# A change to a kernel

A Trainium2 kernel in Tile for eight cores. Each change is traced through the code before it is run; then its result is given, and at the end why.

## The inputs

From the reference program:

~~~python
kernel_name = 'mk_adaln_d1_jaxref_r4_0bc225'
~~~

The reference program's inputs, by name, type and shape, before any split over the cores:

~~~text
L0_attn_x: bfloat16 [8, 2048, 256]
L0_attn_w_qkv: bfloat16 [256, 1536]
L0_attn_b_qkv: bfloat16 [1536]
L0_attn_w_fc: bfloat16 [512, 256]
L0_attn_b_fc: bfloat16 [256]
L0_attn_gamma: bfloat16 [256]
L0_attn_beta: bfloat16 [256]
L0_ffn_W_r: bfloat16 [256, 256]
L0_ffn_W_k: bfloat16 [256, 256]
L0_ffn_W_v: bfloat16 [256, 256]
L0_ffn_mu_r: bfloat16 [256]
L0_ffn_mu_k: bfloat16 [256]
L0_c: bfloat16 [8, 256]
L0_wmod: bfloat16 [256, 1536]
~~~

## The kernel

This version passes the check below.

~~~python
import concourse.bass as bass
from concourse import mybir
from concourse.libnrt import PhysicalAddress, get_dma_mask_from_physical, logical_to_physical_core_id
BF = mybir.dt.bfloat16
F32 = mybir.dt.float32
A = mybir.ActivationFunctionType
O = mybir.AluOpType
AX = mybir.AxisListType
ET = mybir.EngineType
ALL = ("core_a", "core_b", "hbm")
NP = 8
NARM = 512
DL = 0.25
def input_shard_spec():
    return {"L0_attn_x": (ALL, None, None), "L0_c": (ALL, None)}
def kernel(tc, ins, outs):
    nc = tc.nc
    V, S, G, PE = nc.vector, nc.scalar, nc.gpsimd, nc.tensor
    out = outs[0]
    x = ins["L0_attn_x"]
    xv = x[0].rearrange("(b j p) d -> b p j d", p=128, j=2)
    xq = x[0].rearrange("(q j p) d -> q p j d", p=128, j=4)
    ov = out.rearrange("b (u j p) d -> u p b j d", p=128, j=2)
    with tc.sbuf_pool(name="cst", bufs=1) as cst, tc.sbuf_pool(name="wk", bufs=3) as wk, \
            tc.sbuf_pool(name="wk6", bufs=6) as wk6, \
            tc.psum_pool(name="ps", bufs=1) as ps:
        def C(shape, dt, name):
            return cst.tile(shape, dt, name=name)
        def P(shape, dt, name, tag, bufs):
            return ps.tile(shape, dt, name=name, tag=tag, bufs=bufs)
        X = [C([128, 4, 256], BF, f"X{q}") for q in range(4)]
        XH = [C([128, 2, 258], BF, f"XH{b}") for b in range(8)]
        XB = [C([128, 2, 256], BF, f"XB{b}") for b in range(8)]
        XT = [C([128, 2, 512], BF, f"XT{q}") for q in range(4)]
        H = [C([128, 2, 2 + 256], BF, f"H{u}") for u in range(NP)]
        every = [C([128, 7, 2, 256], BF, f"ev{u}") for u in range(NP)]
        mine = [C([128, 2, 256], BF, f"mine{u}") for u in range(NP)]
        row = lambda n: ins[n].rearrange("(o n) -> o n", o=1)
        nc.sync.dma_start(out=X[0][:, 0:2], in_=xv[0])
        nc.sync.dma_start(out=X[0][:, 2:4], in_=xv[1])
        for q in range(1, 4):
            nc.sync.dma_start(out=X[q][:], in_=xq[q])
        crow = C([1, 256], BF, "crow")
        S.dma_start(out=crow[:], in_=ins["L0_c"][:, :])
        brow = C([1, 1536], BF, "brow")
        S.dma_start(out=brow[:], in_=row("L0_attn_b_qkv"))
        bfc = C([1, 256], BF, "bfc")
        S.dma_start(out=bfc[:], in_=row("L0_attn_b_fc"))
        wm = ins["L0_wmod"].rearrange("(k p) n -> p k n", p=128)
        wmA = C([128, 2, 512], BF, "wmA")
        nc.sync.dma_start(out=wmA[:], in_=wm[:, :, 0:512])
        wqkv = C([128, 2, 1536], BF, "wqkv")
        nc.sync.dma_start(out=wqkv[:], in_=ins["L0_attn_w_qkv"].rearrange("(k p) n -> p k n", p=128))
        wmB = C([128, 2, 1024], BF, "wmB")
        nc.sync.dma_start(out=wmB[:], in_=wm[:, :, 512:1536])
        wfc = C([128, 4, 256], BF, "wfc")
        nc.sync.dma_start(out=wfc[:], in_=ins["L0_attn_w_fc"].rearrange("(k p) n -> p k n", p=128))
        gbb = C([128, 2, 256], BF, "gbb")
        for i, n in enumerate(("L0_attn_gamma", "L0_attn_beta")):
            nc.sync.dma_start(out=gbb[:, i, :], in_=row(n).broadcast_to([128, 256]))
        mu_rows = C([1, 2, 256], BF, "mu_rows")
        nc.sync.dma_start(out=mu_rows[:, 0, :], in_=row("L0_ffn_mu_r"))
        nc.sync.dma_start(out=mu_rows[:, 1, :], in_=row("L0_ffn_mu_k"))
        wf = []
        for n in ("W_r", "W_k", "W_v"):
            t = C([128, 2, 256], BF, n)
            nc.sync.dma_start(out=t[:], in_=ins[f"L0_ffn_{n}"].rearrange("(k p) n -> p k n", p=128))
            wf.append(t)
        man = tc.manual_schedule(engines={ET.PE, ET.Activation, ET.DVE, ET.Pool})
        man.__enter__()
        ones = C([128, 512], BF, "ones")
        V.memset(ones[:], 1.0)
        hcol = C([128, 4], BF, "hcol")
        V.memset(hcol[:, 0:1], 0.5)
        V.memset(hcol[:, 1:2], -1.0 / 256)
        V.memset(hcol[:, 2:3], 1.0 / (256 * DL))
        mhalf = C([128, 2], F32, "mhalf")
        V.memset(mhalf[:], -0.5)
        for b in range(8):
            V.memset(XH[b][:, :, 256:258], 1.0)
        V.memset(H[0][:, :, 0:2], 0.0)
        ident = C([128, 128], BF, "ident")
        G.memset(ident[:], 0.0)
        G.affine_select(out=ident[:], in_=ident[:], pattern=[[-1, 128]], compare_op=O.not_equal,
                        fill=1.0, base=0, channel_multiplier=1)
        bqb, bkb = C([33, 512], BF, "bqb"), C([33, 512], BF, "bkb")
        G.memset(bqb[:], 0.0)
        G.memset(bkb[:], 0.0)
        ab = C([128, 4, 128], BF, "ab")
        V.memset(ab[:], 0.0)
        jrow = C([128, 2], F32, "jrow")
        S.activation(jrow[:], mhalf[:], A.Tanh)
        def fill(n, tag="pt"):
            w = P([128, 512], F32, "fill", tag, 2)
            for _ in range(n):
                PE.matmul(w[:], ones[:, 0:128], ones[:], start=True, stop=True)
        gp = [P([128, 512], F32, f"g{k}", "pa", 2) for k in range(2)]
        sts = [C([128, 2, 6], F32, f"st{b}") for b in range(8)]
        mvs = [C([128, 2, 2], F32, f"mv{b}") for b in range(8)]
        ves = [C([128, 2], F32, f"ve{b}") for b in range(8)]
        nms = [C([128, 2], F32, f"nm{b}") for b in range(8)]
        rss = [C([128, 2], F32, f"rs{b}") for b in range(8)]
        nbs = [C([128, 2], F32, f"nb{b}") for b in range(8)]
        def xt(t):
            return X[t // 4][:, t % 4, :]
        def bn(t):
            V.bn_stats(sts[t // 2][:, t % 2, :], xt(t))
        def ag(b):
            for j in range(2):
                V.bn_aggr(mvs[b][:, j, :], sts[b][:, j, :])
        def vn(b):
            V.tensor_scalar(ves[b][:], mvs[b][:, :, 1], 1e-5, None, O.add)
            V.tensor_scalar(nms[b][:], mvs[b][:, :, 0], -1.0, None, O.mult)
            G.tensor_tensor(rss[b][:], ves[b][:], mhalf[:], O.pow)
            if b != 6:
                G.tensor_tensor(nbs[b][:], nms[b][:], rss[b][:], O.mult)
        def apply_act(t):
            b, j = t // 2, t % 2
            S.activation(XH[b][:, j, 0:256], xt(t), A.Identity, bias=nbs[b][:, j:j + 1], scale=rss[b][:, j:j + 1])
        def apply_dve(t):
            b, j = t // 2, t % 2
            V.tensor_scalar(XH[b][:, j, 0:256], xt(t), mvs[b][:, j, 0:1], rss[b][:, j:j + 1], O.subtract, O.mult)
        def gram(t):
            b, j = t // 2, t % 2
            for k in range(2):
                PE.matmul(gp[k][:, k * 128:257], XH[b][:, j, k * 128:(k + 1) * 128], XH[b][:, j, k * 128:257], start=t == 0, stop=t == 15)
        def xtr(q, tag="pt"):
            r = []
            for k in range(2):
                tp = P([128, 512], BF, "tpx", tag, 2)
                for j in range(4):
                    PE.transpose(tp[:, j * 128:(j + 1) * 128], XH[2 * q + j // 2][:, j % 2, k * 128:(k + 1) * 128], ident[:])
                r.append(tp)
            return r
        def xev(q, r, eng):
            for k in range(2):
                if eng[k] == "a":
                    S.activation(XT[q][:, k, :], r[k][:], A.Copy, bias=DL)
                else:
                    V.tensor_scalar(XT[q][:, k, :], r[k][:], DL, None, O.add)
        fill(9)
        ccol = P([128, 2], F32, "ccol", "pv", 1)
        for k in range(2):
            PE.matmul(ccol[:, k:k + 1], crow[:, k * 128:(k + 1) * 128], hcol[0:1, 0:1], start=True, stop=True)
        fill(1)
        th = C([128, 2], F32, "thc")
        sl = C([128, 2], F32, "sl")
        shl = C([128, 2, 4], BF, "shl")
        mc = C([128, 4], F32, "mc")
        ca1 = C([128, 2], F32, "ca1")
        sahl = C([128, 2, 4], BF, "sahl")
        S.activation(th[:], ccol[:], A.Tanh)
        bn(0)
        bn(1)
        ag(0)
        bn(2)
        vn(0)
        bn(3)
        ag(1)
        apply_act(0)
        apply_act(1)
        bn(4)
        vn(1)
        bn(5)
        V.scalar_tensor_tensor(sl[:], th[:], 1.0, ccol[:], O.add, O.mult)
        ag(2)
        V.tensor_copy(shl[:, :, 0], sl[:])
        bn(6)
        V.tensor_tensor(shl[:, :, 1], sl[:], shl[:, :, 0], O.subtract)
        V.tensor_scalar(shl[:, :, 2], shl[:, :, 0], -DL, None, O.mult)
        vn(2)
        bn(7)
        ag(3)
        for t in range(2, 6):
            apply_act(t)
        gram(0)
        fill(1)
        gram(1)
        fill(1)
        gram(2)
        fill(1)
        gram(3)
        mcp = P([128, 4, 2], F32, "mcp", "pv", 1)
        for a in range(4):
            for k in range(2):
                PE.matmul(mcp[:, a, :], wmA[:, k, a * 128:(a + 1) * 128], shl[:, k, 0:2], start=k == 0, stop=k == 1)
        bn(8)
        vn(3)
        bn(9)
        ag(4)
        V.tensor_reduce(mc[:], mcp[:], AX.X, O.add)
        bn(10)
        vn(4)
        V.tensor_scalar(ca1[:], mc[:, 2:4], 1.0, None, O.add)
        V.tensor_copy(sahl[:, :, 0], mc[:, 0:2])
        bn(11)
        ag(5)
        V.tensor_tensor(sahl[:, :, 1], mc[:, 0:2], sahl[:, :, 0], O.subtract)
        V.scalar_tensor_tensor(sahl[:, :, 2], ca1[:], -DL, mc[:, 0:2], O.mult, O.add)
        V.tensor_scalar(sahl[:, :, 2], sahl[:, :, 2], 1.0 / (256 * DL), None, O.mult)
        bn(12)
        vn(5)
        bn(13)
        ag(6)
        wkp, wqd, wvd = C([128, 2, 512], BF, "wkp"), C([128, 2, 512], BF, "wqd"), C([128, 2, 512], BF, "wvd")
        def wscale(dst, off, k):
            V.tensor_scalar(dst[:, k, :], wqkv[:, k, off:off + 512], ca1[:, k:k + 1], None, O.mult)
        bn(14)
        vn(6)
        bn(15)
        ag(7)
        vn(7)
        wscale(wkp, 512, 0)
        wscale(wkp, 512, 1)
        apply_dve(12)
        apply_dve(13)
        wscale(wqd, 0, 0)
        wscale(wqd, 0, 1)
        apply_dve(15)
        wscale(wvd, 1024, 0)
        wscale(wvd, 1024, 1)
        for t in range(6, 12):
            apply_act(t)
        apply_act(14)
        bqf, bkf = C([1, 512], F32, "bqf"), C([1, 512], F32, "bkf")
        bps = [P([128, 512], F32, nm, "pk", 2) for nm in ("bq", "bk")]
        gz = P([128, 2, 256], F32, "gz", "pr", 1)
        work = []
        for w, off in ((0, 0), (1, 512)):
            work.append(lambda w=w, off=off: PE.matmul(bps[w][:], ones[0:1, 0:128], brow[:, off:off + 512], start=True, stop=False))
            for k in range(2):
                for h in range(2):
                    work.append(lambda w=w, off=off, k=k, h=h: PE.matmul(bps[w][:], sahl[:, k, h:h + 1].broadcast_to([128, 128]),
                                                                        wqkv[:, k, off:off + 512], start=False, stop=k == 1 and h == 1))
        for i, o in ((0, 0), (1, 768)):
            for n in range(4):
                k, h = n // 2, n % 2
                work.append(lambda i=i, o=o, n=n, k=k, h=h: PE.matmul(gz[:, i, :], shl[:, k, h:h + 1].broadcast_to([128, 128]),
                                                                     wmB[:, k, o:o + 256], start=n == 0, stop=n == 3))
        for t in range(4, 16):
            gram(t)
            if t < 8:
                fill(1)
            elif t < 13:
                for _ in range(2):
                    work.pop(0)()
            elif t == 13:
                while work:
                    work.pop(0)()
        S.activation(bqb[32:33, :], bps[0][32:33, :], A.Copy)
        fill(2)
        gabs, gsg = C([128, 2, 256], F32, "gabs"), C([128, 2, 256], F32, "gsg")
        g2 = C([128, 2, 256], F32, "g2")
        gs = C([128, 2, 258], BF, "gs")
        wfm = C([128, 4], F32, "wfm")
        jk4 = C([128, 256], BF, "jk4")
        wfcc = C([128, 4, 256], BF, "wfcc")
        for p in range(3):
            V.tensor_scalar(jk4[:], wfc[:, p, :], 1.0 / 256, 0.0, O.mult, O.add, accum_out=wfm[:, p:p + 1])
        S.activation(bqf[:], bps[0][0:1, :], A.Copy)
        V.tensor_copy(gs[:, 0, 0:257], gp[0][:, 0:257])
        S.activation(gs[:, 1, 128:257], gp[1][:, 128:257], A.Copy)
        S.activation(gabs[:, 0, :], gz[:, 0, :], A.Abs, scale=2.0)
        tb = P([128, 128], BF, "tb", "pt", 2)
        PE.transpose(tb[:], gs[:, 0, 128:256], ident[:])
        V.tensor_copy(gs[:, 1, 0:128], tb[:])
        V.tensor_scalar(gsg[:], gz[:], 0.0, 0.5, O.is_ge, O.subtract)
        tsb = C([128, 2, 512], BF, "tsb")
        tz = {}
        for m in (1, 0):
            t = tz[m] = P([128, 512], F32, "tz", "pt", 2)
            for k in range(2):
                PE.matmul(t[:], gs[:, k, m * 128:(m + 1) * 128], wkp[:, k, :], start=k == 0, stop=k == 1)
        rws = []
        for w in (wqd, wkp):
            rw = P([128, 512], F32, "rw", "pa", 2)
            for k in range(2):
                PE.matmul(rw[:], gs[:, k, 256:257].broadcast_to([128, 128]), w[:, k, :], start=k == 0, stop=k == 1)
            rws.append(rw)
        S.activation(tsb[:, 1, :], tz[1][:], A.Copy)
        V.tensor_copy(tsb[:, 0, :], tz[0][:])
        S.activation(bkb[0:1, :], bps[1][0:1, :], A.Copy)
        V.tensor_copy(bqb[0:1, :], rws[0][0:1, :])
        S.activation(bkb[32:33, :], rws[1][32:33, :], A.Copy)
        S.activation(bkf[:], bps[1][0:1, :], A.Copy, scale=2048.0)
        V.scalar_tensor_tensor(g2[:, 0, :], gabs[:, 0, :], 0.5, gsg[:, 0, :], O.max, O.mult)
        V.tensor_scalar(jk4[:], wfc[:, 3, :], 1.0 / 256, 0.0, O.mult, O.add, accum_out=wfm[:, 3:4])
        for p in range(4):
            V.tensor_scalar(wfcc[:, p, :], wfc[:, p, :], wfm[:, p:p + 1], None, O.subtract)
        S.activation(gabs[:, 1, :], gz[:, 1, :], A.Abs, scale=2.0)
        gg, gbeta = C([128, 256], BF, "gg"), C([128, 256], BF, "gbeta")
        G.tensor_tensor(gbeta[:], gbb[:, 1, :], g2[:, 0, :], O.mult)
        G.tensor_tensor(gg[:], gbb[:, 0, :], g2[:, 0, :], O.mult)
        def xb(b):
            for j in range(2):
                G.tensor_tensor(XB[b][:, j, :], xt(2 * b + j), gbeta[:], O.add)
        for b in range(4):
            xb(b)
        bvp = P([128, 4], F32, "bvp", "pr", 1)
        for p in range(4):
            c = slice(1024 + p * 128, 1024 + (p + 1) * 128)
            PE.matmul(bvp[:, p:p + 1], brow[:, c], hcol[0:1, 2:3], start=True, stop=False)
            for k in range(2):
                PE.matmul(bvp[:, p:p + 1], wqkv[:, k, c], sahl[:, k, 2:3], start=False, stop=k == 1)
        scp = P([128, 4, 64], F32, "scp", "pv", 1)
        hs = [(p, h, slice(p * 128 + h * 64, p * 128 + h * 64 + 64), scp[h * 64:h * 64 + 64, p, :]) for p in range(4) for h in range(2)]
        for p, h, c, o in hs:
            for k in range(2):
                PE.matmul(o, wqd[:, k, c], tsb[:, k, c], start=p == 0 and k == 0, stop=False)
        for p, h, c, o in hs:
            PE.matmul(o, bqb[:, c], bkb[:, c], start=False, stop=False)
        for p, h, c, o in hs:
            PE.matmul(o, bqf[:, c], bkf[:, c], start=False, stop=p == 3)
        tv = []
        for h2 in range(2):
            t = P([128, 2, 256], BF, "tv", "pt", 2)
            for i in range(2):
                p = 2 * h2 + i
                for k in range(2):
                    PE.transpose(t[:, i, k * 128:(k + 1) * 128], wvd[:, k, p * 128:(p + 1) * 128], ident[:])
            tv.append(t)
        rr = P([128, 256], F32, "rr", "pa", 2)
        PE.matmul(rr[:], ones[0:1, 0:128], bfc[:], start=True, stop=False)
        for k in range(2):
            PE.matmul(rr[:], shl[:, k, 0:1].broadcast_to([128, 128]), wmA[:, k, 0:256], start=False, stop=False)
            PE.matmul(rr[:], shl[:, k, 2:3].broadcast_to([128, 128]), wmA[:, k, 256:512], start=False, stop=k == 1)
        r0 = xtr(0, "pk")
        mup = P([128, 8], F32, "mup", "pr", 1)
        for a in range(2):
            for k in range(2):
                PE.matmul(mup[:, 2 * a + k:2 * a + k + 1], mu_rows[:, a, k * 128:(k + 1) * 128], ones[0:1, 0:1], start=True, stop=True)
        fill(4, "pa")
        mq = C([128, 4], F32, "mq")
        cb1 = C([128, 2], F32, "cb1")
        mu, mu1 = C([128, 4], F32, "mu"), C([128, 4], F32, "mu1")
        wrc, wrp = C([128, 2, 256], BF, "wrc"), C([128, 2, 256], BF, "wrp")
        wkc, wkpv = C([128, 2, 256], BF, "wkc"), C([128, 2, 256], BF, "wkpv")
        wvf = C([128, 2, 256], BF, "wvf")
        def ffn_t(a):
            t = P([128, 2, 256], BF, "tpf", "pt", 2)
            for k in range(2):
                for m in range(2):
                    PE.transpose(t[:, k, m * 128:(m + 1) * 128], wf[a][:, m, k * 128:(k + 1) * 128], ident[:])
            return t
        mx, ex = C([128, 4], F32, "mx"), C([128, 4, 64], F32, "ex")
        sm, rec = C([128, 4], F32, "sm"), C([128, 4], F32, "rec")
        V.tensor_reduce(mx[:], scp[:], AX.X, O.max)
        V.tensor_tensor(ex[:], scp[:], mx[:].unsqueeze(2).broadcast_to([128, 4, 64]), O.subtract)
        S.activation(ex[:], ex[:], A.Exp, scale=0.125)
        bvs = C([128, 4], F32, "bvs")
        V.tensor_copy(bvs[:], bvp[:])
        wvt = C([128, 4, 256], BF, "wvt")
        V.tensor_scalar(wvt[:, 0, :], tv[0][:, 0, :], bvs[:, 0:1], None, O.add)
        for p in (2, 3):
            S.activation(wvt[:, p, :], tv[1][:, p - 2, :], A.Identity, bias=bvs[:, p:p + 1])
        V.tensor_reduce(sm[:], ex[:], AX.X, O.add)
        V.reciprocal(rec[:], sm[:])
        for h in range(2):
            r = slice(h * 64, h * 64 + 64)
            V.tensor_tensor(ab[r, :, r], ex[r], rec[r].unsqueeze(2).broadcast_to([64, 4, 64]), O.mult)
        V.tensor_scalar(wvt[:, 1, :], tv[0][:, 1, :], bvs[:, 1:2], None, O.add)
        rsum, rneg = C([128, 1], F32, "rsum"), C([128, 2], F32, "rneg")
        rrs = C([128, 256], F32, "rrs")
        S.activation(rrs[:], rr[:], A.Copy, scale=1.0 / (256 * DL), accum_out=rsum[:])
        xev(0, r0, "aa")
        dic = C([128, 2, 256], F32, "dic")
        vts = C([128, 4, 256], BF, "vts")
        vps = []
        for h2 in range(2):
            vp = P([128, 2, 256], F32, "vp", "pk", 2)
            for i in range(2):
                PE.matmul(vp[:, i, :], ab[:, 2 * h2 + i, :], wvt[:, 2 * h2 + i, :], start=True, stop=True)
            vps.append(vp)
        V.tensor_scalar(rneg[:], ca1[:], rsum[:], -1.0 / 256, O.add, O.mult)
        V.tensor_copy(vts[:, 0:2, :], vps[0][:])
        S.activation(vts[:, 2:4, :], vps[1][:], A.Copy)
        for k in range(2):
            V.tensor_scalar(dic[:, k, :], rrs[:], rneg[:, k:k + 1], None, O.add)
        for k in range(2):
            V.scalar_tensor_tensor(dic[:, k, k * 128:(k + 1) * 128], ident[:], ca1[:, k:k + 1],
                                   dic[:, k, k * 128:(k + 1) * 128], O.mult, O.add)
        V.tensor_copy(mu[:], mup[:, 0:4])
        V.tensor_scalar(mu1[:], mup[:, 0:4], -1.0, 1.0, O.mult, O.add)
        tk = ffn_t(1)
        tr_ = ffn_t(0)
        for k in range(2):
            S.activation(wkc[:, k, :], tk[:, k, :], A.Copy, scale=mu[:, 2 + k:3 + k])
        for k in range(2):
            S.activation(wrc[:, k, :], tr_[:, k, :], A.Copy, scale=mu[:, k:k + 1])
        msb = C([128, 2, 256], BF, "msb")
        mps = []
        for k in range(2):
            mp = P([128, 256], F32, "mp", "pk", 2)
            for p in range(4):
                PE.matmul(mp[:], vts[:, p, k * 128:(k + 1) * 128], wfcc[:, p, :], start=p == 0, stop=p == 3)
            mps.append(mp)
        mcq = P([128, 4, 2], F32, "mcq", "pv", 1)
        for a in range(4):
            for k in range(2):
                PE.matmul(mcq[:, a, :], wmB[:, k, 256 + a * 128:256 + (a + 1) * 128], shl[:, k, 0:2], start=k == 0, stop=k == 1)
        fill(1, "pa")
        for k in range(2):
            V.tensor_tensor(msb[:, k, :], mps[k][:], dic[:, k, :], O.add)
        V.tensor_reduce(mq[:], mcq[:], AX.X, O.add)
        sb_c = mq[:, 0:2]
        for k in range(2):
            V.tensor_scalar(wkpv[:, k, :], tk[:, k, :], mu1[:, 2 + k:3 + k], None, O.mult)
        V.tensor_scalar(cb1[:], mq[:, 2:4], 1.0, None, O.add)
        for k in range(2):
            V.tensor_scalar(wrp[:, k, :], tr_[:, k, :], mu1[:, k:k + 1], None, O.mult)
        V.scalar_tensor_tensor(g2[:, 1, :], gabs[:, 1, :], 0.5, gsg[:, 1, :], O.max, O.mult)
        def ffn_v():
            t = ffn_t(2)
            for k in range(2):
                V.scalar_tensor_tensor(wvf[:, k, :], t[:, k, :], 0.5, g2[:, 1, :], O.mult, O.mult)
        x1s, pks, prs, kas, ths, pys, r1s, mv2s, r2s = {}, {}, {}, {}, {}, {}, {}, {}, {}
        def stA_pe(u):
            q, j0 = u // 2, 2 * (u % 2)
            py = pys[u] = P([128, 2, 256], F32, "py", "pa", 2)
            for i in range(2):
                for k in range(2):
                    PE.matmul(py[:, i, :], XT[q][:, k, (j0 + i) * 128:(j0 + i + 1) * 128], msb[:, k, :], start=k == 0, stop=k == 1)
        def stA(u):
            ss = wk.tile([128, 2], F32, name="ss")
            jk = wk.tile([128, 256], BF, name="jk")
            for i in range(2):
                S.activation(jk[:], pys[u][:, i, :], A.Square, scale=1.0 / 16, accum_out=ss[:, i:i + 1])
            return ss
        def stA_eps(u, ss):
            v1 = wk.tile([128, 2], F32, name="v1")
            r1 = r1s[u] = wk.tile([128, 2], F32, name="r1")
            V.tensor_scalar(v1[:], ss[:], 1e-6, None, O.add)
            G.tensor_tensor(r1[:], v1[:], mhalf[:], O.pow)
        def stB(u):
            py, r1 = pys.pop(u), r1s.pop(u)
            t1 = wk.tile([128, 2, 256], BF, name="t1")
            for i in range(2):
                V.scalar_tensor_tensor(t1[:, i, :], py[:, i, :], r1[:, i:i + 1], gg[:], O.mult, O.mult)
            x1 = x1s[u] = wk6.tile([128, 2, 256], BF, name="x1")
            V.tensor_tensor(x1[:], t1[:], XB[u][:], O.add)
            st = wk.tile([128, 2, 6], F32, name="st2")
            mv = mv2s[u] = wk.tile([128, 2, 2], F32, name="mv2")
            for i in range(2):
                V.bn_stats(st[:, i, :], x1[:, i, :])
            for i in range(2):
                V.bn_aggr(mv[:, i, :], st[:, i, :])
            v2 = wk.tile([128, 2], F32, name="v2")
            r2 = r2s[u] = wk.tile([128, 2], F32, name="r2")
            nm = wk.tile([128, 1], F32, name="nm2")
            nb = wk.tile([128, 1], F32, name="nb2")
            V.tensor_scalar(v2[:], mv[:, :, 1], 1e-5, None, O.add)
            V.tensor_scalar(nm[:], mv[:, 1, 0:1], -1.0, None, O.mult)
            G.tensor_tensor(r2[:], v2[:], mhalf[:], O.pow)
            G.tensor_tensor(nb[:], nm[:], r2[:, 1:2], O.mult)
            return nb
        n2s, pts = {}, {}
        def stC_n2(u, nb):
            n2 = n2s[u] = wk.tile([128, 2, 256], BF, name="n2")
            mv, r2, x1 = mv2s.pop(u), r2s.pop(u), x1s[u]
            V.tensor_scalar(n2[:, 0, :], x1[:, 0, :], mv[:, 0, 0:1], r2[:, 0:1], O.subtract, O.mult)
            S.activation(n2[:, 1, :], x1[:, 1, :], A.Identity, bias=nb[:], scale=r2[:, 1:2])
        def stC_tr(u):
            n2 = n2s.pop(u)
            pt = P([128, 2, 256], BF, "pth", "pt", 2)
            for i in range(2):
                for k in range(2):
                    PE.transpose(pt[:, k, i * 128:(i + 1) * 128], n2[:, i, k * 128:(k + 1) * 128], ident[:])
            for k in range(2):
                S.activation(H[u][:, k, 2:258], pt[:, k, :], A.Identity, bias=sb_c[:, k:k + 1], scale=cb1[:, k:k + 1])
            if u + 1 < NP:
                G.tensor_copy(H[u + 1][:, :, 1:2], H[u][:, :, 257:258])
        def stD_k(u):
            pk = P([128, 2, 256], F32, "pk", "pk", 2)
            for d in range(2):
                n = 0
                for k in range(2):
                    for w, sh in ((wkpv, 1), (wkc, 0)):
                        PE.matmul(pk[:, d, :], w[:, k, d * 128:(d + 1) * 128], H[u][:, k, 2 - sh:258 - sh], start=n == 0, stop=n == 3)
                        n += 1
            kr = wk.tile([128, 2, 256], BF, name="kr")
            S.activation(kr[:], pk[:], A.Relu)
            return kr
        def stD_sq(u, kr):
            ka = kas[u] = wk.tile([128, 2, 256], BF, name="ka")
            G.tensor_tensor(ka[:], kr[:], kr[:], O.mult)
        def stD_r(u):
            pr = P([128, 2, 256], F32, "pr", "pr", 1)
            for i in range(2):
                n = 0
                for k in range(2):
                    for w, sh in ((wrp, 1), (wrc, 0)):
                        a = 2 + i * 128 - sh
                        PE.matmul(pr[:, i, :], H[u][:, k, a:a + 128], w[:, k, :], start=n == 0, stop=n == 3)
                        n += 1
            th = ths[u] = wk.tile([128, 2, 256], BF, name="th")
            S.activation(th[:], pr[:], A.Tanh, scale=0.5)
        def stE_pe(u):
            ka = kas.pop(u)
            pv = P([128, 2, 256], F32, "pv", "pv", 1)
            for i in range(2):
                for k in range(2):
                    PE.matmul(pv[:, i, :], ka[:, k, i * 128:(i + 1) * 128], wvf[:, k, :], start=k == 0, stop=k == 1)
            return pv
        def stE(u, pv):
            pd = wk.tile([128, 2, 256], BF, name="pd")
            V.scalar_tensor_tensor(pd[:], ths.pop(u)[:], 1.0, pv[:], O.add, O.mult)
            V.tensor_tensor(mine[u][:], pd[:], x1s.pop(u)[:], O.add)
        with tc.collective(replica_groups=[list(range(8))], shared_outs=[t[:] for t in every], sems=NP,
                           alternate_barrier_sems=True) as cc:
            def send(u):
                for arm in tc.SwitchCoreId([ET.Pool, ET.SP], n=NARM):
                    r = arm.logical % 8
                    if r == 0:
                        cc.wait_entry_barrier(synchronizes=[every[u][:]])
                        cc.wait_inc(cc.sems[u], 3 * 16 + 4 * 8, acquire=[every[u][:]])
                        nc.sync.dma_start(out=ov[u][:, 0], in_=mine[u][:])
                        for i in range(2):
                            nc.sync.dma_start(out=ov[u][:, 1:8, i], in_=every[u][:, :, i])
                    else:
                        root = logical_to_physical_core_id(arm.logical - r, arm.node_id_4, trn_type="TRN2")
                        pa = PhysicalAddress.from_phys(root, node_id=arm.node_id_4)
                        mask = get_dma_mask_from_physical(arm.pa.phys, root)
                        cc.remote_dma(every[u][:, r - 1], mine[u][:], remote_sem=cc.sems[u], pid=pa.pnc,
                                      routing_id=pa.rid, dma_engine_mask=mask)
            for i in range(NP + 3):
                a, b, d, e = i, i - 1, i - 2, i - 3
                if a < NP:
                    stA_pe(a)
                    ss = stA(a)
                if 0 <= b < NP:
                    nb = stB(b)
                if a < NP:
                    stA_eps(a, ss)
                if e >= 0:
                    pv = stE_pe(e)
                if 0 <= d < NP:
                    kr = stD_k(d)
                    stD_sq(d, kr)
                    stD_r(d)
                if e >= 0:
                    stE(e, pv)
                if 0 <= b < NP:
                    stC_n2(b, nb)
                    stC_tr(b)
                if i < 3:
                    r = xtr(i + 1)
                    xev(i + 1, r, "aa")
                if i == 0:
                    ffn_v()
                if i + 4 < NP:
                    xb(i + 4)
                if e >= 0:
                    send(e)
        man.__exit__(None, None, None)
~~~

## The check

Each version is built for the chip and then run in the instruction-level simulator with its race detector on. The run must end, and the outputs must be finite and agree with the reference within bounds. A version can fail by a data race, a semaphore race, a deadlock, NaN or inf, wrong values, a read of memory that it has not written, or a refusal by the build. The simulator fills memory that was never written with NaN and refuses most reads of bytes that still belong to an earlier tile. Tile gives a tile its slot at its first write; tiles of one tag take their slots in the order in which the code first writes them, while other ready work may be reordered; a deadlock over slots is found when the kernel is built.

## Change 1, to the kernel above

~~~diff
--- before.py
+++ after.py
@@ -49,10 +49,10 @@
         wm = ins["L0_wmod"].rearrange("(k p) n -> p k n", p=128)
         wmA = C([128, 2, 512], BF, "wmA")
         nc.sync.dma_start(out=wmA[:], in_=wm[:, :, 0:512])
+        wmB = C([128, 2, 1024], BF, "wmB")
+        nc.sync.dma_start(out=wmB[:], in_=wm[:, :, 512:1536])
         wqkv = C([128, 2, 1536], BF, "wqkv")
         nc.sync.dma_start(out=wqkv[:], in_=ins["L0_attn_w_qkv"].rearrange("(k p) n -> p k n", p=128))
-        wmB = C([128, 2, 1024], BF, "wmB")
-        nc.sync.dma_start(out=wmB[:], in_=wm[:, :, 512:1536])
         wfc = C([128, 4, 256], BF, "wfc")
         nc.sync.dma_start(out=wfc[:], in_=ins["L0_attn_w_fc"].rearrange("(k p) n -> p k n", p=128))
         gbb = C([128, 2, 256], BF, "gbb")
@@ -173,13 +173,18 @@
         ag(3)
         for t in range(2, 6):
             apply_act(t)
+        bqf, bkf = C([1, 512], F32, "bqf"), C([1, 512], F32, "bkf")
+        bps = [P([128, 512], F32, nm, "pk", 2) for nm in ("bq", "bk")]
+        gz = P([128, 2, 256], F32, "gz", "pr", 1)
         gram(0)
         fill(1)
         gram(1)
         fill(1)
         gram(2)
         fill(1)
+        PE.matmul(bps[0][:], ones[0:1, 0:128], brow[:, 0:512], start=True, stop=False)
         gram(3)
+        PE.matmul(bps[1][:], ones[0:1, 0:128], brow[:, 512:1024], start=True, stop=False)
         mcp = P([128, 4, 2], F32, "mcp", "pv", 1)
         for a in range(4):
             for k in range(2):
@@ -210,61 +215,56 @@
         bn(15)
         ag(7)
         vn(7)
+        gabs, gsg = C([128, 2, 256], F32, "gabs"), C([128, 2, 256], F32, "gsg")
+        g2 = C([128, 2, 256], F32, "g2")
+        wfm = C([128, 4], F32, "wfm")
+        jk4 = C([128, 256], BF, "jk4")
+        wfcc = C([128, 4, 256], BF, "wfcc")
+        def wmean(p):
+            V.tensor_scalar(jk4[:], wfc[:, p, :], 1.0 / 256, 0.0, O.mult, O.add, accum_out=wfm[:, p:p + 1])
+        def gate(i):
+            V.tensor_scalar(gsg[:, i, :], gz[:, i, :], 0.0, 0.5, O.is_ge, O.subtract)
+            V.scalar_tensor_tensor(g2[:, i, :], gabs[:, i, :], 0.5, gsg[:, i, :], O.max, O.mult)
         wscale(wkp, 512, 0)
-        wscale(wkp, 512, 1)
         apply_dve(12)
         apply_dve(13)
-        wscale(wqd, 0, 0)
-        wscale(wqd, 0, 1)
+        wscale(wkp, 512, 1)
         apply_dve(15)
-        wscale(wvd, 1024, 0)
-        wscale(wvd, 1024, 1)
         for t in range(6, 12):
             apply_act(t)
+        S.activation(gabs[:], gz[:], A.Abs, scale=2.0)
         apply_act(14)
-        bqf, bkf = C([1, 512], F32, "bqf"), C([1, 512], F32, "bkf")
-        bps = [P([128, 512], F32, nm, "pk", 2) for nm in ("bq", "bk")]
-        gz = P([128, 2, 256], F32, "gz", "pr", 1)
+        gate(0)
         work = []
-        for w, off in ((0, 0), (1, 512)):
-            work.append(lambda w=w, off=off: PE.matmul(bps[w][:], ones[0:1, 0:128], brow[:, off:off + 512], start=True, stop=False))
-            for k in range(2):
-                for h in range(2):
-                    work.append(lambda w=w, off=off, k=k, h=h: PE.matmul(bps[w][:], sahl[:, k, h:h + 1].broadcast_to([128, 128]),
-                                                                        wqkv[:, k, off:off + 512], start=False, stop=k == 1 and h == 1))
         for i, o in ((0, 0), (1, 768)):
             for n in range(4):
                 k, h = n // 2, n % 2
                 work.append(lambda i=i, o=o, n=n, k=k, h=h: PE.matmul(gz[:, i, :], shl[:, k, h:h + 1].broadcast_to([128, 128]),
                                                                      wmB[:, k, o:o + 256], start=n == 0, stop=n == 3))
+        for w, off in ((0, 0), (1, 512)):
+            for k in range(2):
+                for h in range(2):
+                    work.append(lambda w=w, off=off, k=k, h=h: PE.matmul(bps[w][:], sahl[:, k, h:h + 1].broadcast_to([128, 128]),
+                                                                        wqkv[:, k, off:off + 512], start=False, stop=k == 1 and h == 1))
         for t in range(4, 16):
             gram(t)
-            if t < 8:
-                fill(1)
-            elif t < 13:
-                for _ in range(2):
-                    work.pop(0)()
-            elif t == 13:
-                while work:
-                    work.pop(0)()
+            for _ in range(2 if t < 8 else 1):
+                work.pop(0)()
+        assert not work
         S.activation(bqb[32:33, :], bps[0][32:33, :], A.Copy)
-        fill(2)
-        gabs, gsg = C([128, 2, 256], F32, "gabs"), C([128, 2, 256], F32, "gsg")
-        g2 = C([128, 2, 256], F32, "g2")
+        fill(1)
         gs = C([128, 2, 258], BF, "gs")
-        wfm = C([128, 4], F32, "wfm")
-        jk4 = C([128, 256], BF, "jk4")
-        wfcc = C([128, 4, 256], BF, "wfcc")
-        for p in range(3):
-            V.tensor_scalar(jk4[:], wfc[:, p, :], 1.0 / 256, 0.0, O.mult, O.add, accum_out=wfm[:, p:p + 1])
-        S.activation(bqf[:], bps[0][0:1, :], A.Copy)
         V.tensor_copy(gs[:, 0, 0:257], gp[0][:, 0:257])
         S.activation(gs[:, 1, 128:257], gp[1][:, 128:257], A.Copy)
-        S.activation(gabs[:, 0, :], gz[:, 0, :], A.Abs, scale=2.0)
+        S.activation(bkb[0:1, :], bps[1][0:1, :], A.Copy)
         tb = P([128, 128], BF, "tb", "pt", 2)
         PE.transpose(tb[:], gs[:, 0, 128:256], ident[:])
+        wmean(0)
         V.tensor_copy(gs[:, 1, 0:128], tb[:])
-        V.tensor_scalar(gsg[:], gz[:], 0.0, 0.5, O.is_ge, O.subtract)
+        wscale(wqd, 0, 0)
+        wscale(wqd, 0, 1)
+        wmean(1)
+        gate(1)
         tsb = C([128, 2, 512], BF, "tsb")
         tz = {}
         for m in (1, 0):
@@ -279,29 +279,34 @@
             rws.append(rw)
         S.activation(tsb[:, 1, :], tz[1][:], A.Copy)
         V.tensor_copy(tsb[:, 0, :], tz[0][:])
-        S.activation(bkb[0:1, :], bps[1][0:1, :], A.Copy)
+        S.activation(bqf[:], bps[0][0:1, :], A.Copy)
         V.tensor_copy(bqb[0:1, :], rws[0][0:1, :])
         S.activation(bkb[32:33, :], rws[1][32:33, :], A.Copy)
         S.activation(bkf[:], bps[1][0:1, :], A.Copy, scale=2048.0)
-        V.scalar_tensor_tensor(g2[:, 0, :], gabs[:, 0, :], 0.5, gsg[:, 0, :], O.max, O.mult)
-        V.tensor_scalar(jk4[:], wfc[:, 3, :], 1.0 / 256, 0.0, O.mult, O.add, accum_out=wfm[:, 3:4])
-        for p in range(4):
-            V.tensor_scalar(wfcc[:, p, :], wfc[:, p, :], wfm[:, p:p + 1], None, O.subtract)
-        S.activation(gabs[:, 1, :], gz[:, 1, :], A.Abs, scale=2.0)
+        wscale(wvd, 1024, 0)
+        wscale(wvd, 1024, 1)
+        wmean(2)
+        wmean(3)
         gg, gbeta = C([128, 256], BF, "gg"), C([128, 256], BF, "gbeta")
         G.tensor_tensor(gbeta[:], gbb[:, 1, :], g2[:, 0, :], O.mult)
         G.tensor_tensor(gg[:], gbb[:, 0, :], g2[:, 0, :], O.mult)
         def xb(b):
             for j in range(2):
                 G.tensor_tensor(XB[b][:, j, :], xt(2 * b + j), gbeta[:], O.add)
-        for b in range(4):
-            xb(b)
-        bvp = P([128, 4], F32, "bvp", "pr", 1)
+        xb(0)
+        xb(1)
+        for p in range(4):
+            G.tensor_scalar(wfcc[:, p, :], wfc[:, p, :], wfm[:, p:p + 1], None, O.subtract)
+        xb(2)
+        xb(3)
+        bvp = P([128, 512], F32, "bvp", "pr", 1)
         for p in range(4):
             c = slice(1024 + p * 128, 1024 + (p + 1) * 128)
             PE.matmul(bvp[:, p:p + 1], brow[:, c], hcol[0:1, 2:3], start=True, stop=False)
             for k in range(2):
                 PE.matmul(bvp[:, p:p + 1], wqkv[:, k, c], sahl[:, k, 2:3], start=False, stop=k == 1)
+        for _ in range(5):
+            PE.matmul(bvp[:, 256:512], ones[:, 0:128], ones[:, 0:256], start=True, stop=True)
         scp = P([128, 4, 64], F32, "scp", "pv", 1)
         hs = [(p, h, slice(p * 128 + h * 64, p * 128 + h * 64 + 64), scp[h * 64:h * 64 + 64, p, :]) for p in range(4) for h in range(2)]
         for p, h, c, o in hs:
@@ -329,7 +334,7 @@
         for a in range(2):
             for k in range(2):
                 PE.matmul(mup[:, 2 * a + k:2 * a + k + 1], mu_rows[:, a, k * 128:(k + 1) * 128], ones[0:1, 0:1], start=True, stop=True)
-        fill(4, "pa")
+        fill(1, "pa")
         mq = C([128, 4], F32, "mq")
         cb1 = C([128, 2], F32, "cb1")
         mu, mu1 = C([128, 4], F32, "mu"), C([128, 4], F32, "mu1")
@@ -348,7 +353,7 @@
         V.tensor_tensor(ex[:], scp[:], mx[:].unsqueeze(2).broadcast_to([128, 4, 64]), O.subtract)
         S.activation(ex[:], ex[:], A.Exp, scale=0.125)
         bvs = C([128, 4], F32, "bvs")
-        V.tensor_copy(bvs[:], bvp[:])
+        V.tensor_copy(bvs[:], bvp[:, 0:4])
         wvt = C([128, 4, 256], BF, "wvt")
         V.tensor_scalar(wvt[:, 0, :], tv[0][:, 0, :], bvs[:, 0:1], None, O.add)
         for p in (2, 3):
@@ -372,21 +377,15 @@
                 PE.matmul(vp[:, i, :], ab[:, 2 * h2 + i, :], wvt[:, 2 * h2 + i, :], start=True, stop=True)
             vps.append(vp)
         V.tensor_scalar(rneg[:], ca1[:], rsum[:], -1.0 / 256, O.add, O.mult)
+        V.tensor_scalar(dic[:, 0, :], rrs[:], rneg[:, 0:1], None, O.add)
         V.tensor_copy(vts[:, 0:2, :], vps[0][:])
         S.activation(vts[:, 2:4, :], vps[1][:], A.Copy)
-        for k in range(2):
-            V.tensor_scalar(dic[:, k, :], rrs[:], rneg[:, k:k + 1], None, O.add)
+        V.tensor_scalar(dic[:, 1, :], rrs[:], rneg[:, 1:2], None, O.add)
         for k in range(2):
             V.scalar_tensor_tensor(dic[:, k, k * 128:(k + 1) * 128], ident[:], ca1[:, k:k + 1],
                                    dic[:, k, k * 128:(k + 1) * 128], O.mult, O.add)
-        V.tensor_copy(mu[:], mup[:, 0:4])
-        V.tensor_scalar(mu1[:], mup[:, 0:4], -1.0, 1.0, O.mult, O.add)
         tk = ffn_t(1)
         tr_ = ffn_t(0)
-        for k in range(2):
-            S.activation(wkc[:, k, :], tk[:, k, :], A.Copy, scale=mu[:, 2 + k:3 + k])
-        for k in range(2):
-            S.activation(wrc[:, k, :], tr_[:, k, :], A.Copy, scale=mu[:, k:k + 1])
         msb = C([128, 2, 256], BF, "msb")
         mps = []
         for k in range(2):
@@ -401,6 +400,12 @@
         fill(1, "pa")
         for k in range(2):
             V.tensor_tensor(msb[:, k, :], mps[k][:], dic[:, k, :], O.add)
+        V.tensor_copy(mu[:], mup[:, 0:4])
+        V.tensor_scalar(mu1[:], mup[:, 0:4], -1.0, 1.0, O.mult, O.add)
+        for k in range(2):
+            S.activation(wkc[:, k, :], tk[:, k, :], A.Copy, scale=mu[:, 2 + k:3 + k])
+        for k in range(2):
+            S.activation(wrc[:, k, :], tr_[:, k, :], A.Copy, scale=mu[:, k:k + 1])
         V.tensor_reduce(mq[:], mcq[:], AX.X, O.add)
         sb_c = mq[:, 0:2]
         for k in range(2):
@@ -408,103 +413,111 @@
         V.tensor_scalar(cb1[:], mq[:, 2:4], 1.0, None, O.add)
         for k in range(2):
             V.tensor_scalar(wrp[:, k, :], tr_[:, k, :], mu1[:, k:k + 1], None, O.mult)
-        V.scalar_tensor_tensor(g2[:, 1, :], gabs[:, 1, :], 0.5, gsg[:, 1, :], O.max, O.mult)
         def ffn_v():
             t = ffn_t(2)
             for k in range(2):
                 V.scalar_tensor_tensor(wvf[:, k, :], t[:, k, :], 0.5, g2[:, 1, :], O.mult, O.mult)
-        x1s, pks, prs, kas, ths, pys, r1s, mv2s, r2s = {}, {}, {}, {}, {}, {}, {}, {}, {}
+        x1s, pks, prs, kas, ths, pys, r1s, mv2s, r2s, sss, v1s, sts2 = ({} for _ in range(12))
+        v2s, nm2s, nb2s, n2s, pts, krs, pvs, pds = ({} for _ in range(8))
         def stA_pe(u):
             q, j0 = u // 2, 2 * (u % 2)
             py = pys[u] = P([128, 2, 256], F32, "py", "pa", 2)
             for i in range(2):
                 for k in range(2):
                     PE.matmul(py[:, i, :], XT[q][:, k, (j0 + i) * 128:(j0 + i + 1) * 128], msb[:, k, :], start=k == 0, stop=k == 1)
-        def stA(u):
-            ss = wk.tile([128, 2], F32, name="ss")
+        def stA_sq(u):
+            ss = sss[u] = wk.tile([128, 2], F32, name="ss")
             jk = wk.tile([128, 256], BF, name="jk")
             for i in range(2):
                 S.activation(jk[:], pys[u][:, i, :], A.Square, scale=1.0 / 16, accum_out=ss[:, i:i + 1])
-            return ss
-        def stA_eps(u, ss):
-            v1 = wk.tile([128, 2], F32, name="v1")
+        def stA_eps(u):
+            v1 = v1s[u] = wk.tile([128, 2], F32, name="v1")
+            V.tensor_scalar(v1[:], sss.pop(u)[:], 1e-6, None, O.add)
+        def stA_pow(u):
             r1 = r1s[u] = wk.tile([128, 2], F32, name="r1")
-            V.tensor_scalar(v1[:], ss[:], 1e-6, None, O.add)
-            G.tensor_tensor(r1[:], v1[:], mhalf[:], O.pow)
-        def stB(u):
+            G.tensor_tensor(r1[:], v1s.pop(u)[:], mhalf[:], O.pow)
+        def stB_1(u):
             py, r1 = pys.pop(u), r1s.pop(u)
             t1 = wk.tile([128, 2, 256], BF, name="t1")
+            x1 = x1s[u] = wk6.tile([128, 2, 256], BF, name="x1")
+            st = sts2[u] = wk.tile([128, 2, 6], F32, name="st2")
             for i in range(2):
                 V.scalar_tensor_tensor(t1[:, i, :], py[:, i, :], r1[:, i:i + 1], gg[:], O.mult, O.mult)
-            x1 = x1s[u] = wk6.tile([128, 2, 256], BF, name="x1")
-            V.tensor_tensor(x1[:], t1[:], XB[u][:], O.add)
-            st = wk.tile([128, 2, 6], F32, name="st2")
-            mv = mv2s[u] = wk.tile([128, 2, 2], F32, name="mv2")
+            for i in range(2):
+                V.tensor_tensor(x1[:, i, :], t1[:, i, :], XB[u][:, i, :], O.add)
             for i in range(2):
                 V.bn_stats(st[:, i, :], x1[:, i, :])
-            for i in range(2):
-                V.bn_aggr(mv[:, i, :], st[:, i, :])
-            v2 = wk.tile([128, 2], F32, name="v2")
-            r2 = r2s[u] = wk.tile([128, 2], F32, name="r2")
-            nm = wk.tile([128, 1], F32, name="nm2")
-            nb = wk.tile([128, 1], F32, name="nb2")
+        def stB_ag(u, i):
+            if i == 0:
+                mv2s[u] = wk.tile([128, 2, 2], F32, name="mv2")
+            V.bn_aggr(mv2s[u][:, i, :], sts2[u][:, i, :])
+        def stB_v(u):
+            mv = mv2s[u]
+            v2 = v2s[u] = wk.tile([128, 2], F32, name="v2")
+            nm = nm2s[u] = wk.tile([128, 1], F32, name="nm2")
             V.tensor_scalar(v2[:], mv[:, :, 1], 1e-5, None, O.add)
             V.tensor_scalar(nm[:], mv[:, 1, 0:1], -1.0, None, O.mult)
-            G.tensor_tensor(r2[:], v2[:], mhalf[:], O.pow)
-            G.tensor_tensor(nb[:], nm[:], r2[:, 1:2], O.mult)
-            return nb
-        n2s, pts = {}, {}
-        def stC_n2(u, nb):
+        def stB_pow(u):
+            r2 = r2s[u] = wk.tile([128, 2], F32, name="r2")
+            nb = nb2s[u] = wk.tile([128, 1], F32, name="nb2")
+            G.tensor_tensor(r2[:], v2s.pop(u)[:], mhalf[:], O.pow)
+            G.tensor_tensor(nb[:], nm2s.pop(u)[:], r2[:, 1:2], O.mult)
+        def stC_n2(u):
             n2 = n2s[u] = wk.tile([128, 2, 256], BF, name="n2")
-            mv, r2, x1 = mv2s.pop(u), r2s.pop(u), x1s[u]
+            mv, r2, nb, x1 = mv2s.pop(u), r2s.pop(u), nb2s.pop(u), x1s[u]
             V.tensor_scalar(n2[:, 0, :], x1[:, 0, :], mv[:, 0, 0:1], r2[:, 0:1], O.subtract, O.mult)
             S.activation(n2[:, 1, :], x1[:, 1, :], A.Identity, bias=nb[:], scale=r2[:, 1:2])
         def stC_tr(u):
             n2 = n2s.pop(u)
-            pt = P([128, 2, 256], BF, "pth", "pt", 2)
+            pt = pts[u] = P([128, 2, 256], BF, "pth", "pt", 2)
             for i in range(2):
                 for k in range(2):
                     PE.transpose(pt[:, k, i * 128:(i + 1) * 128], n2[:, i, k * 128:(k + 1) * 128], ident[:])
+        def stC_h(u):
+            pt = pts.pop(u)
             for k in range(2):
                 S.activation(H[u][:, k, 2:258], pt[:, k, :], A.Identity, bias=sb_c[:, k:k + 1], scale=cb1[:, k:k + 1])
+        def stC_carry(u):
             if u + 1 < NP:
                 G.tensor_copy(H[u + 1][:, :, 1:2], H[u][:, :, 257:258])
         def stD_k(u):
-            pk = P([128, 2, 256], F32, "pk", "pk", 2)
+            pk = pks[u] = P([128, 2, 256], F32, "pk", "pk", 2)
             for d in range(2):
                 n = 0
                 for k in range(2):
-                    for w, sh in ((wkpv, 1), (wkc, 0)):
+                    for w, sh in ((wkc, 0), (wkpv, 1)):
                         PE.matmul(pk[:, d, :], w[:, k, d * 128:(d + 1) * 128], H[u][:, k, 2 - sh:258 - sh], start=n == 0, stop=n == 3)
                         n += 1
-            kr = wk.tile([128, 2, 256], BF, name="kr")
-            S.activation(kr[:], pk[:], A.Relu)
-            return kr
-        def stD_sq(u, kr):
+        def stD_relu(u):
+            kr = krs[u] = wk.tile([128, 2, 256], BF, name="kr")
+            S.activation(kr[:], pks.pop(u)[:], A.Relu)
+        def stD_sq(u):
+            kr = krs.pop(u)
             ka = kas[u] = wk.tile([128, 2, 256], BF, name="ka")
             G.tensor_tensor(ka[:], kr[:], kr[:], O.mult)
         def stD_r(u):
-            pr = P([128, 2, 256], F32, "pr", "pr", 1)
+            pr = prs[u] = P([128, 2, 256], F32, "pr", "pr", 1)
             for i in range(2):
                 n = 0
                 for k in range(2):
-                    for w, sh in ((wrp, 1), (wrc, 0)):
+                    for w, sh in ((wrc, 0), (wrp, 1)):
                         a = 2 + i * 128 - sh
                         PE.matmul(pr[:, i, :], H[u][:, k, a:a + 128], w[:, k, :], start=n == 0, stop=n == 3)
                         n += 1
+        def stD_tanh(u):
             th = ths[u] = wk.tile([128, 2, 256], BF, name="th")
-            S.activation(th[:], pr[:], A.Tanh, scale=0.5)
+            S.activation(th[:], prs.pop(u)[:], A.Tanh, scale=0.5)
         def stE_pe(u):
             ka = kas.pop(u)
-            pv = P([128, 2, 256], F32, "pv", "pv", 1)
+            pv = pvs[u] = P([128, 2, 256], F32, "pv", "pv", 1)
             for i in range(2):
                 for k in range(2):
                     PE.matmul(pv[:, i, :], ka[:, k, i * 128:(i + 1) * 128], wvf[:, k, :], start=k == 0, stop=k == 1)
-            return pv
-        def stE(u, pv):
-            pd = wk.tile([128, 2, 256], BF, name="pd")
-            V.scalar_tensor_tensor(pd[:], ths.pop(u)[:], 1.0, pv[:], O.add, O.mult)
-            V.tensor_tensor(mine[u][:], pd[:], x1s.pop(u)[:], O.add)
+        def stE_pd(u):
+            pd = pds[u] = wk.tile([128, 2, 256], BF, name="pd")
+            V.scalar_tensor_tensor(pd[:], ths.pop(u)[:], 1.0, pvs.pop(u)[:], O.add, O.mult)
+        def stE_out(u):
+            V.tensor_tensor(mine[u][:], pds.pop(u)[:], x1s.pop(u)[:], O.add)
         with tc.collective(replica_groups=[list(range(8))], shared_outs=[t[:] for t in every], sems=NP,
                            alternate_barrier_sems=True) as cc:
             def send(u):
@@ -522,33 +535,46 @@
                         mask = get_dma_mask_from_physical(arm.pa.phys, root)
                         cc.remote_dma(every[u][:, r - 1], mine[u][:], remote_sem=cc.sems[u], pid=pa.pnc,
                                       routing_id=pa.rid, dma_engine_mask=mask)
-            for i in range(NP + 3):
-                a, b, d, e = i, i - 1, i - 2, i - 3
-                if a < NP:
+            on = lambda u: 0 <= u < NP
+            for i in range(NP + 4):
+                a, b, c, d, e = i, i - 1, i - 2, i - 3, i - 4
+                if on(c):
+                    stC_n2(c)
+                if on(a):
                     stA_pe(a)
-                    ss = stA(a)
-                if 0 <= b < NP:
-                    nb = stB(b)
-                if a < NP:
-                    stA_eps(a, ss)
-                if e >= 0:
-                    pv = stE_pe(e)
-                if 0 <= d < NP:
-                    kr = stD_k(d)
-                    stD_sq(d, kr)
+                    stA_sq(a)
+                if on(b):
+                    stB_1(b)
+                    stB_ag(b, 0)
+                if on(d):
+                    stD_k(d)
+                    stD_relu(d)
+                if on(a):
+                    stA_eps(a)
+                    stA_pow(a)
+                if on(b):
+                    stB_ag(b, 1)
+                if on(e):
+                    stE_pe(e)
+                    stE_pd(e)
+                if on(b):
+                    stB_v(b)
+                    stB_pow(b)
+                if on(c):
+                    stC_tr(c)
+                    stC_h(c)
+                    stC_carry(c)
+                if on(e):
+                    stE_out(e)
+                    send(e)
+                if on(d):
                     stD_r(d)
-                if e >= 0:
-                    stE(e, pv)
-                if 0 <= b < NP:
-                    stC_n2(b, nb)
-                    stC_tr(b)
+                    stD_tanh(d)
+                    stD_sq(d)
                 if i < 3:
-                    r = xtr(i + 1)
-                    xev(i + 1, r, "aa")
-                if i == 0:
+                    xev(i + 1, xtr(i + 1), "aa")
+                if i == 2:
                     ffn_v()
-                if i + 4 < NP:
+                if 4 <= i + 4 < NP:
                     xb(i + 4)
-                if e >= 0:
-                    send(e)
         man.__exit__(None, None, None)
~~~

### Trace

1. The diff in order.
   - `wmB`'s load moves before `wqkv`'s on the SP queue.
   - `bqf`, `bkf`, `bps` (tag "pk") and `gz` (tag "pr") are named earlier, and the two bias matmuls that open `bps` sit around `gram(3)`.
   - `gabs`, `gsg`, `g2`, `wfm`, `jk4` and `wfcc` are named before the `wscale` calls. `wmean` and `gate` are new helpers.
   - `S.activation(gabs[:], gz[:], A.Abs, scale=2.0)` and `gate(0)` come before the `work` list. `work` is reordered with `gz` first.
   - The gram loop pops 2 or 1 items a trip, and the later `Abs` calls are removed.
   - `wscale(wqd)`, `wscale(wvd)`, `bqf`, `bkb` and `wmean` move. `wfcc` goes to Pool.
   - `bvp` grows to [128, 512], and five filler matmuls write columns 256:512.
   - `dic`, `mu`, `mu1`, `wkc` and `wrc` are reordered.
   - The stage functions are split, and the loop runs `NP + 4` trips.

2. DMA order. `wmB` and `wqkv` are separate tiles, each written by one DMA, and their readers come later in the code. Tile places the waits on completion. Closed.

3. `bps` opening. `bps[0]` gets `start=True, stop=False` before `gram(3)`, and `bps[1]` after it. The fills between go to tag "pt", the grams to "pa" and `mcp` to "pv". Live tiles never share a bank, so no other `start=True` clears the `has_written` bits of a `bps` bank, which on the Trainium skill's PSUM page are cleared per bank and quadrant. `brow` is loaded at the top. The later items use `start=False` and accumulate, the last with stop at k=1, h=1. Closed.

4. The `work` count. `gz` gives 2 x 4 = 8 items and `bps` gives 2 x 2 x 2 = 8, in all 16. Trips t=4..7 pop 2 each, 8 items, which is all of `gz`. Trips t=8..15 pop 1 each, 8 items, which is all of `bps`. `assert not work` holds.

5. Who writes `gz` before its first reader? The code order is as follows.
   - `gz = P([128, 2, 256], F32, "gz", "pr", 1)` is a `tile()` call only, with no write and so no slot.
   - `gram(0)` to `gram(3)`, the two `bps` matmuls and `mcp` do not touch `gz`.
   - After `apply_act(6)` to `apply_act(11)` comes `S.activation(gabs[:], gz[:], A.Abs, scale=2.0)`, a read of all of `gz`.
   - `apply_act(14)` follows, then `gate(0)`, whose first line `V.tensor_scalar(gsg[:, i, :], gz[:, i, :], ...)` reads `gz` again.
   - Only then is `work = []` built. Its lambdas are not instructions until `work.pop(0)()` runs inside `for t in range(4, 16)`. The first `gz` matmul is issued after `gram(4)`.

6. Could an earlier line write `gz` by another name? Tag "pr" has one slot and `gz` is the first tile of that tag in the code. `bvp` and `mup` come later. No memset touches it. In the version before the change the `Abs` and the `is_ge` stood after the gram loop, so the eight matmuls preceded them. Now they precede the eight matmuls.

7. Could the queues still put the matmuls first on the machine? The placement on the ACT queue after `apply_act(11)` looks timed for PE having finished `gram(7)`. But dependencies are recorded per instruction as the code issues it, from the tile's access history. When the `Abs` is recorded, the history of `gz` is empty, so it gets no wait on PE. The later matmuls become writes after a read and must wait for the `Abs` and for `gate(0)`. The code order is therefore the order enforced: the read first, of a tile that has no slot and no data.

8. Does this end as a cycle instead? The `Abs` itself needs nothing from PE. PE's first `gz` matmul would wait for ACT and DVE, which wait on earlier work: `apply_act(11)` needs `nbs[5]`, and `apply_dve(15)` needs `rss[7]`. None of these needs a matmul after `gram(4)`, so the data edges alone form no cycle. A tile whose slot is given at its first write has no slot when it is read. The builder's handling of that is not printed. The plain fact is a read of never-written memory.

9. `gate(1)` reads `gz[:, 1]` after the loop, when it is written, but it also reads `gabs[:, 1]`, which came from the early read. The stale value would flow into `g2[:, 0]`, `gg`, `gbeta` and every output, and into `wvf` through `g2[:, 1]`.

10. `bvp`. Columns 0:4 are complete before the fillers, which use `start=True` on 256:512 of the same bank. That clears bits and leaves the data, and no further accumulation follows, so `bvp[:, 0:4]` is intact. 512 x 4 bytes is one bank. Closed.

11. `G.tensor_scalar` on `wfcc` reads SBUF only: `wfc`, and `wfm` from `wmean(0..3)`, all issued before. Pool touches no PSUM here. `wqd` is scaled before `rws` and `scp` use it, `wvd` before the `tv` transposes, and `bkb`, `bqf` and `bkf` before `scp`. Closed.

12. `mup` (tag "pr") is read by the later `mu` copy. The next "pr" tile is the first `pr`, at i=3, far after it. `tk` and `tr_` hold both "pt" slots until the `wkc`, `wrc`, `wkpv` and `wrp` lines. The next "pt" tile is written by `xtr(1)` at i=0, after them in the code, and those readers need only `mup` and the transposes. No slot cycle is seen.

13. The loop. The two unpackings hold 12 and 8 names, which match the ranges. At i=0 only a=0 runs, then `xtr(1)`. At i=2, `stA_pe(2)` reads `XT[1]`, written at i=0. At i=5, a=5, b=4, c=3, d=2, e=1: `stD_k(2)` needs `H[2]` column 1 from `stC_carry(1)` at i=3, which is done. `x1` lives from trip u+1 to u+4, so four are live of 6 slots. `ths` and `kas` are made at u+3 and used at u+4, with 3 slots. At i=11 only e=7 runs, and `send(7)` follows `stE_out(7)`. `wvf` is written at i=2 and first read at i=4. Closed.

14. Weighing. The one fault is the read of `gz` on ACT, then on DVE, before any instruction writes it. It is certain on every schedule and precedes the rest of the kernel. The forecast is a read of unwritten memory, with a builder refusal or a slot deadlock as less likely forms of the same fault.

Verdict before the run: it reads memory that it has not written, or goes out of bounds (chance of passing: 4 in 100).

### Result

The version read memory that it had not written, or went out of bounds.

~~~text
concourse.bass_interp.WorkerFailure: Worker process crashed during simulation: 1 (exit code 1), 2 (exit code 1), 3 (exit code 1), 4 (exit code 1), 5 (exit code 1), 6 (exit code 1), 7 (exit code 1), 8 (exit code 1)
Worker 1 raised RuntimeError: Attempt to read data for psum tensor gz_331 (id: 8) accessed memory that's uninitialized
(The other workers' errors are in this exception's `raised`, and on stderr.)
~~~

## Why change 1 failed

Another version passed the same check. Against the failing version:

~~~diff
--- before.py
+++ after.py
@@ -230,11 +230,6 @@
         apply_dve(13)
         wscale(wkp, 512, 1)
         apply_dve(15)
-        for t in range(6, 12):
-            apply_act(t)
-        S.activation(gabs[:], gz[:], A.Abs, scale=2.0)
-        apply_act(14)
-        gate(0)
         work = []
         for i, o in ((0, 0), (1, 768)):
             for n in range(4):
@@ -246,11 +241,20 @@
                 for h in range(2):
                     work.append(lambda w=w, off=off, k=k, h=h: PE.matmul(bps[w][:], sahl[:, k, h:h + 1].broadcast_to([128, 128]),
                                                                         wqkv[:, k, off:off + 512], start=False, stop=k == 1 and h == 1))
-        for t in range(4, 16):
+        for t in range(4, 8):
+            if t > 5:
+                apply_act(t)
             gram(t)
-            for _ in range(2 if t < 8 else 1):
+            for _ in range(2):
                 work.pop(0)()
-        assert not work
+        for t in range(8, 12):
+            apply_act(t)
+        S.activation(gabs[:], gz[:], A.Abs, scale=2.0)
+        apply_act(14)
+        gate(0)
+        for t in range(8, 16):
+            gram(t)
+            work.pop(0)()
         S.activation(bqb[32:33, :], bps[0][32:33, :], A.Copy)
         fill(1)
         gs = C([128, 2, 258], BF, "gs")
~~~

`gz` is only named by `gz = P([128, 2, 256], F32, "gz", "pr", 1)`. The first instruction in code order that touches it is `S.activation(gabs[:], gz[:], A.Abs, scale=2.0)`, followed by `gate(0)`, which reads it on the Vector engine. The eight matmuls that write `gz` are lambdas put into `work` afterwards, and they become instructions only at `work.pop(0)()` in the later `for t in range(4, 16)` loop. A dependency follows the order in which instructions are issued in the code, so the `Abs` waits for no matmul, and the matmuls come after it. The simulator names `gz_331`, a PSUM tensor, as uninitialized; the message names no instruction, but the only readers issued before the matmuls are the `Abs` and the first line of `gate(0)`.

The repair's first hunk removes the `Abs` and `gate(0)` from before `work`. Its second hunk runs grams 4 to 7 with two pops each, which issues all eight `gz` matmuls, and only then issues the `Abs` and `gate(0)`. That is a cure: the read now follows its writers.

A chip would be harmed too: the Trainium skill's PSUM page says nothing resets PSUM data within a process, so the read would return leftovers (0.0 in the first kernel of a fresh process), which flow through `gabs` and `g2` into `gg` and the outputs.

The trace in hindsight. The forecast was right. Step 5 decided it by separating the `tile()` call and the lambdas from issued instructions; step 6 excluded another writer, and step 7 excluded a rescue by the queues. The recounts hold: 16 `work` items, with the eight `gz` items popped at t=4 to 7. Step 8 left open a build refusal or a slot deadlock; the result settles that the build produced a program and the simulator stopped at the read.

To carry over. When a reader is moved ahead of a loop that runs deferred lambdas, check that the lambdas writing its tile have already been called at that point in the code; naming the tile or queuing the lambda writes nothing.
